# A change to a kernel

A Trainium2 kernel in raw Bass. Each change is traced through the code before it is run; then its result is given, and at the end why.

## The inputs

The reference program's inputs, by name, type and shape:

~~~text
x: float32 [4, 512, 256]
fside_16xSxS_0: float32 [16, 512, 512]
cond_64: float32 [4, 64]
mask_BxS_bk0: bool [4, 512]
mask_BxS_bf1: bool [4, 512]
L0_cond_g_in: float32 [256]
L0_cond_null_attn_bias: float32 [16]
L0_cond_Wq: float32 [256, 1024]
L0_cond_Wkv: float32 [256, 128]
L0_cond_Wo: float32 [1024, 256]
L0_cond_g_out: float32 [256]
L0_ffn_weight: float32 [256, 256]
L1_cond_g_norm: float32 [256]
L1_cond_Wq: float32 [256, 1024]
L1_cond_Wkv: float32 [256, 128]
L1_cond_q_scale: float32 [64]
L1_cond_k_scale: float32 [64]
L1_cond_null_attn_bias: float32 [16]
L1_cond_w0: float32 [1, 256]
L1_cond_b0: float32 [256]
L1_cond_g0: float32 [256]
L1_cond_w1: float32 [256, 256]
L1_cond_b1: float32 [256]
L1_cond_g1: float32 [256]
L1_cond_w2: float32 [256, 16]
L1_cond_b2: float32 [16]
L1_cond_Wout: float32 [1024, 256]
L1_cond_g_out: float32 [256]
L1_ffn_w_router: float32 [256, 8]
L1_ffn_w1: float32 [8, 256, 1024]
L1_ffn_w2: float32 [8, 1024, 256]
L1_ffn_bias: float32 [1, 1, 256]
L2_cond_wt: float32 [8, 256]
L2_cond_wg: float32 [8, 64]
L2_cond_w_gate: float32 [8, 256, 128]
L2_cond_w_up: float32 [8, 256, 128]
L2_cond_w_down: float32 [8, 128, 256]
L2_cond_sw_gate: float32 [256, 256]
L2_cond_sw_up: float32 [256, 256]
L2_cond_sw_down: float32 [256, 256]
L2_ffn_Wr: float32 [256, 8]
L2_ffn_W1: float32 [8, 256, 1024]
L2_ffn_W2: float32 [8, 1024, 256]
L3_cond_g_norm: float32 [256]
L3_cond_Wq: float32 [256, 1024]
L3_cond_Wkv: float32 [256, 128]
L3_cond_q_scale: float32 [64]
L3_cond_k_scale: float32 [64]
L3_cond_null_attn_bias: float32 [16]
L3_cond_w0: float32 [1, 256]
L3_cond_b0: float32 [256]
L3_cond_g0: float32 [256]
L3_cond_w1: float32 [256, 256]
L3_cond_b1: float32 [256]
L3_cond_g1: float32 [256]
L3_cond_w2: float32 [256, 16]
L3_cond_b2: float32 [16]
L3_cond_Wout: float32 [1024, 256]
L3_cond_g_out: float32 [256]
L3_ffn_gate_w: float32 [8, 256]
L3_ffn_w1: float32 [8, 256, 512]
L3_ffn_w2: float32 [8, 512, 256]
L3_ffn_w3: float32 [8, 256, 512]
~~~

## The kernel

This version passes the check below. Parts that the changes do not touch are left out, as marked.

~~~python
from contextlib import ExitStack, contextmanager
import concourse.bass as bass
from concourse import mybir
F32 = mybir.dt.float32
BF16 = mybir.dt.bfloat16
I32 = mybir.dt.int32
U8 = mybir.dt.uint8
ALU = mybir.AluOpType
ACT = mybir.ActivationFunctionType
AX = mybir.AxisListType
ds = bass.ds
P = 128
B, S, D = 4, 512, 256
T = B * S
NT = T // P
QT = S // P
KD = D // P
H, DH = 16, 64
# ... lines 19 to 23 left out
class Memory:
# ... lines 25 to 40 left out
    def sem(self, name):
        self.semaphores.append(self.nc.alloc_semaphore(name=f"{self.prefix}_{name}"))
        return self.semaphores[-1]
# ... lines 44 to 66 left out
def row(ap_1d, partitions=P):
    n = ap_1d.shape[0]
    return ap_1d.rearrange("(a n) -> a n", a=1).to_broadcast([partitions, n])
def make_constants(nc, c, x):
    with ExitStack() as stack:
        m = Memory(nc, stack, "const")
        filled = m.sem("filled")
        done = m.sem("done")
# ... lines 75 to 79 left out
        def _(pool):
            pool.memset(c.ident[:], 0.0).then_inc(filled, 1)
# ... lines 82 to 86 left out
            pool.affine_select(out=c.ident[:], in_=c.ident[:], compare_op=ALU.not_equal, fill=1.0, base=0,
# ... lines 88 to 91 left out
def relative_bias(nc, c, layers):
    with ExitStack() as stack:
# ... lines 94 to 106 left out
        loaded = [m.sem(f"loaded{j}") for j in J]
        rev_stored = [m.sem(f"rev_stored{j}") for j in J]
        names = "dist_made link mv_ready rooting rstd_ready pre_ready act_ready t_ready t_copied h_ready o_ready row_ready".split()
        (dist_made, link_s, mv_ready, rooting, rstd_ready, pre_ready, act_ready, t_ready, t_copied, h_ready, o_ready, row_ready) = (m.sem(x) for x in names)
# ... lines 111 to 195 left out
        def _(pe):
            for n in range(2):
                for j in J:
# ... lines 199 to 201 left out
                    for k in range(KD):
                        for t in range(QT):
                            last = nc.tensor.transpose(t_ps[j][:, k, t * P:(t + 1) * P], act[j][:, t, k * P:(k + 1) * P], c.ident[:])
# ... lines 205 to 218 left out
NULLS = 2 * DH + H
def attention_inputs(nc, c, l, w, cond, mask, stack, block):
# ... lines 221 to 224 left out
    wq = m.sb("wq", [P, KD, H * DH])
# ... lines 226 to 228 left out
    null_k, nsq, nn = m.sb("null_k", [P, DH]), m.sb("nsq", [P, DH]), m.sb("nn", [P, 1])
    qs, ks = m.sb("qs", [P, DH]), m.sb("ks", [P, DH])
    stats, mv = m.sb("stats", [P, B, QT, 6]), m.sb("mv", [P, B, QT, 2])
    xn = c.h
    kf, ksq, kn = m.sb("kf", [P, B, QT, DH]), m.sb("ksq", [P, QT, DH]), m.sb("kn", [P, B, QT])
    kdup = [m.sb(f"kdup{n}", [P, QT, 2, DH]) for n in range(2)]
    sq = [m.sb(f"sq{n}", [P, H, DH]) for n in range(2)]
    q_sb = [m.sb(f"q_sb{n}", [P, H, DH]) for n in range(4)] if cosine else None
# ... lines 237 to 241 left out
    (loaded, cleared, link_s, xn_ready, xt_ready, xt_copied, kv_ready, kv_read, kdup_ready, kt_ready, kt_copied, wn_ready) = (m.sem(s) for s in names)
    names = "mv_ready rooting rstd_ready null_summed null_floored null_root k_summed k_floored k_root q_summed q_floored q_root".split()
    (mv_ready, rooting, rstd_ready, null_summed, null_floored, null_root, k_summed, k_floored, k_root, q_summed, q_floored, q_root) = (m.sem(s) for s in names)
    names = "q_ready q_copied q_squared q_kept qt_ready qt_copied_a qt_copied_v nsn_scaled nsn_ready".split()
    (q_ready, q_copied, q_squared, q_kept, qt_ready, qt_copied_a, qt_copied_v, nsn_scaled, nsn_ready) = (m.sem(s) for s in names)
# ... lines 247 to 249 left out
    def _(sp):
# ... lines 251 to 255 left out
        sp.dma_start(wkv[:, :, 0:2 * DH], w["Wkv"].rearrange("(k p) n -> p k n", p=P)).then_inc(loaded, 16)
        sp.dma_start(wq[:], w["Wq"].rearrange("(k p) n -> p k n", p=P)).then_inc(loaded, 16)
        for n in range(2):
            sp.dma_start(mask_w[DH * n:DH * n + 1, :], mask.rearrange("b s -> (b s)").rearrange("(a n) -> a n", a=1)).then_inc(loaded, 16)
# ... lines 260 to 292 left out
    def _(dve):
# ... lines 294 to 298 left out
        def null_and_mask():
# ... lines 300 to 307 left out
            for n in range(2):
                at = slice(DH * n, DH * n + 1)
# ... lines 310 to 314 left out
            flat = wq[:].rearrange("p k (h d) -> p (k h) d", d=DH)
            pair = null_k[:].unsqueeze(1).to_broadcast([P, H, DH])
            for k in range(KD):
                link(nc.vector.scalar_tensor_tensor(out=sq[k][:], in0=flat[:, H * k:H * (k + 1), :], scalar=-1.0 if cosine else -DH ** -0.5, in1=pair,
                                                    op0=ALU.mult, op1=ALU.mult))
                nc.vector.tensor_reduce(wkv[:, k, 2 * DH:], sq[k][:], AX.X, ALU.add).then_inc(wn_ready, 1)
# ... lines 321 to 339 left out
        def keys(b):
            dve.wait_ge(kv_read, 3 * (b + 1))
            if cosine:
                dve.wait_ge(k_root, b + 1)
                link(nc.vector.tensor_tensor(kf[:, b, :, :], kf[:, b, :, :], kn[:, b, :].unsqueeze(2).to_broadcast([P, QT, DH]), ALU.mult))
            if b >= 2:
                dve.wait_ge(kt_ready, b - 1)
            for n in range(2):
                if cosine:
                    nc.vector.tensor_tensor(kdup[b % 2][:, :, n, :], kf[:, b, :, :], ks[:].unsqueeze(1).to_broadcast([P, QT, DH]), ALU.mult).then_inc(kdup_ready, 1)
                else:
                    nc.vector.tensor_scalar(kdup[b % 2][:, :, n, :], kf[:, b, :, :], DH ** -0.5, None, ALU.mult).then_inc(kdup_ready, 1)
# ... lines 352 to 354 left out
        def keep_q(t):
            dve.wait_ge(q_copied, t + 1)
            dve.wait_ge(q_root, t + 1)
            nc.vector.tensor_tensor(q_sb[t % 4][:], q_sb[t % 4][:], qn[:, t, :].unsqueeze(2).to_broadcast([P, H, DH]), ALU.mult).then_inc(q_kept, 1)
# ... lines 359 to 395 left out
    def _(a):
        def take_xt(b):
            a.wait_ge(xt_ready, b + 1)
            for k in range(KD):
                nc.scalar.activation(c.xt[:, k, S * b:S * (b + 1)], x_ps[:, k, :], ACT.Copy, scale=g[:, k:k + 1]).then_inc(xt_copied, 1)
        def take_kv(b):
            a.wait_ge(kv_ready, b + 1)
            kv = x_ps[:].rearrange("p k s -> p (k s)").rearrange("p (k s) -> p k s", k=KD)[:, :, 0:2 * NULLS].rearrange("p k (t n) -> p k t n", n=NULLS)
            nc.scalar.activation(kf[:, b, :, :].rearrange("p (k t) d -> p k t d", k=KD), kv[:, :, :, 0:DH], ACT.Copy).then_inc(kv_read, 1)
            nc.scalar.activation(c.v[:, QT * b:QT * (b + 1), :].rearrange("p (k t) d -> p k t d", k=KD), kv[:, :, :, DH:2 * DH], ACT.Copy).then_inc(kv_read, 1)
            nc.scalar.activation(c.nsn[:, b, :, :].rearrange("p (k t) d -> p k t d", k=KD), kv[:, :, :, 2 * DH:], ACT.Copy).then_inc(kv_read, 1)
        def take_kt(b):
            a.wait_ge(kt_ready, b + 1)
            nc.scalar.activation(c.kt[:, b, :], x_ps[:, 0, :], ACT.Copy).then_inc(kt_copied, 1)
        def take_q(t):
# ... lines 411 to 414 left out
            nc.scalar.activation(q_sb[t % 4][:].rearrange("p h d -> p (h d)"), flat, ACT.Copy).then_inc(q_copied, 1)
# ... lines 416 to 420 left out
        def turned_q(t):
            a.wait_ge(qt_ready, t + 1)
            nc.scalar.activation(c.qt[:, :, P * t:P * (t + 1)], qt_ps[:], ACT.Copy).then_inc(qt_copied_a, 1)
        def take_qt(n):
            b, i = wide_q[n]
            a.wait_ge(q_ready, n + 1)
            nc.scalar.activation(c.qt[:, i, S * b:S * (b + 1)], q_ps[n // 2 % 2][:, n % 2, :], ACT.Copy).then_inc(qt_copied_a, 1)
# ... lines 428 to 458 left out
    def _(pe):
        def turn_x(b):
# ... lines 461 to 463 left out
            for k in range(KD):
                for t in range(QT):
                    last = nc.tensor.transpose(x_ps[:, k, t * P:(t + 1) * P], xn[:, QT * b + t, k * P:(k + 1) * P], c.ident[:])
# ... lines 467 to 476 left out
        def turn_k(b):
# ... lines 478 to 481 left out
            for t in range(QT):
                last = nc.tensor.transpose(x_ps[:, 0, t * P:(t + 1) * P], kdup[b % 2][:, t, :, :].rearrange("p n d -> p (n d)"), c.ident[:])
            last.then_inc(kt_ready, 1)
        def project_q(t):
            if t >= 2:
                pe.wait_ge(q_copied, t - 1)
                pe.wait_ge(q_squared, t - 1)
            for n in range(2):
                for k in range(KD):
                    last = nc.tensor.matmul(q_ps[t % 2][:, n, :], c.xt[:, k, P * t:P * (t + 1)], wq[:, k, S * n:S * (n + 1)], start=(k == 0), stop=(k == KD - 1))
            last.then_inc(q_ready, 1)
        def turn_q(t):
            pe.wait_ge(q_kept, t + 1)
            if t:
                pe.wait_ge(qt_copied_a, t)
            for i in range(HP):
                last = nc.tensor.transpose(qt_ps[:, i, :], q_sb[t % 4][:, 2 * i:2 * i + 2, :].rearrange("p h d -> p (h d)"), c.ident[:])
            last.then_inc(qt_ready, 1)
        def project_qt(n):
            b, i = wide_q[n]
            if n >= 4:
                pe.wait_ge(qt_copied_v if n % 2 else qt_copied_a, n // 2 - 1)
            for k in range(KD):
                last = nc.tensor.matmul(q_ps[n // 2 % 2][:, n % 2, :], wq[:, k, P * i:P * (i + 1)], c.xt[:, k, S * b:S * (b + 1)], start=(k == 0), stop=(k == KD - 1))
            last.then_inc(q_ready, 1)
        pe.wait_ge(loaded, 16 * n_loads)
        turn_x(0)
        for b in range(B):
            pe.wait_ge(xt_copied, KD * (b + 1))
            if cosine:
                for j in range(QT):
                    t = QT * b + j
                    project_q(t)
                    if j == 0:
                        project_kv(b)
                    if j == 2 and b + 1 < B:
                        turn_x(b + 1)
                    if j == 3:
                        turn_k(b)
                    if t >= 2:
                        turn_q(t - 2)
            else:
                for i in range(HP):
                    project_qt(HP * b + i)
                    if i == 1:
                        project_kv(b)
                    if i == 4 and b + 1 < B:
                        turn_x(b + 1)
                    if i == 7:
                        turn_k(b)
        if cosine:
            for t in (NT - 2, NT - 1):
                turn_q(t)
def rounds(engine, n, one):
    one(0, True, False)
    with engine.Fori(1, n - 1) as i:
        one(i, False, False)
    one(n - 1, False, True)
def counted(engine, value):
    return value if isinstance(value, int) else engine.to_reg(value)
def attention(nc, c, l, bias_of, causal_select):
    cosine = l != 0
    ORDER = (0, 3, 1, 2)
    NG = HP * QT
    NP = NG * B
    ROUND = QT * B
    LAG = 3
    with ExitStack() as stack:
        m = Memory(nc, stack, f"att{l}")
        if cosine:
            bias = [[m.sb(f"bias{n}{hh}", [P, S]) for hh in range(2)] for n in range(2)]
        else:
            bias = [[[m.sb(f"bias{n}{hh}{q}", [P, P * (q + 1)]) for q in range(QT)] for hh in range(2)] for n in range(2)]
        sc = [c.h[:, QT * n:QT * (n + 1), :].rearrange("p t d -> p (t d)").rearrange("p (h s) -> p h s", h=2) for n in range(4)]
        pr = [m.sb(f"pr{n}", [P, 2, S]) for n in range(3)]
        pt = [m.sb(f"pt{n}", [P, 2 * S]) for n in range(4)]
        nmax, rsum, rinv = (m.sb(x, [P, B, QT, H]) for x in ("nmax", "rsum", "rinv"))
        rexp = m.sb("rexp", [P, B, 2, DH])
        rb_sb = m.sb("rb_sb", [P, B, P])
        s_ps = [[m.ps(f"s_ps{n}{hh}", [P, S]) for hh in range(2)] for n in range(2)]
        pt_ps = m.ps("pt_ps", [P, 2, 2 * QT, DH])
# ... lines 563 to 585 stand in the diff
                sp.wait_ge(c.bands_stored, 32)
            for i in range(HP):
                if i >= 2:
                    sp.wait_ge(s_read, 2 * ROUND * (i - 1))
                if cosine:
                    for hh in range(2):
                        sp.dma_start(bias[i % 2][hh][:], bias_of(i, hh)).then_inc(bias_loaded[i % 2][0], 16)
                else:
                    for q in ORDER:
                        for hh in range(2):
                            sp.dma_start(bias[i % 2][hh][q][:], bias_of(i, hh, q)).then_inc(bias_loaded[i % 2][q], 16)
        @block.gpsimd
        def _(pool):
            def select(i, q):
                if causal_select:
                    pool.wait_ge(bias_loaded[i % 2][q], 32 * (i // 2 + 1))
                    for hh in range(2):
                        diag = bias[i % 2][hh][q][:, P * q:P * (q + 1)]
                        pool.affine_select(out=diag, in_=diag, compare_op=ALU.is_ge, fill=NEG, base=0,
                                           pattern=[[-1, P]], channel_multiplier=1).then_inc(bias_ready, 1)
            for q in ORDER[0:2]:
                select(0, q)
            for G in range(NG):
                if G + 2 < NG:
                    i, q, _ = steps[B * (G + 2)]
                    select(i, q)
                pool.wait_ge(s_read, 2 * B * (G + 1))
                pool.tensor_tensor(group_ap(c.p_null, G), group_ap(nmax, G), group_ap(c.nsn, G), ALU.subtract).then_inc(null_less, 1)
                pool.wait_ge(null_ready, G + 1)
                pool.wait_ge(p_ready, 2 * B * (G + 1))
                pool.tensor_tensor(group_ap(rsum, G), group_ap(rsum, G), group_ap(c.p_null, G), ALU.add).then_inc(sum_ready, 1)
                pool.wait_ge(rinv_ready, G + 1)
                if G:
                    pool.wait_ge(rb_ready, G)
                pool.tensor_copy(rexp[:], group_ap(rinv, G).unsqueeze(3).to_broadcast([P, B, 2, DH])).then_inc(rexp_ready, 1)
                pool.tensor_tensor(group_ap(c.p_null, G), group_ap(c.p_null, G), group_ap(rinv, G), ALU.mult).then_inc(null_out, 1)
            pool.wait_ge(null_out, NG)
        @block.vector
        def _(dve):
            def largest(p):
                i, q, b = steps[p]
                n = P * (q + 1)
                if p % B == 0:
                    if causal_select:
                        dve.wait_ge(bias_ready, 2 * (p // B + 1))
                    elif p % ROUND == 0:
                        dve.wait_ge(bias_loaded[i % 2][0], 32 * (i // 2 + 1))
                for hh in range(2):
                    h = 2 * i + hh
                    dve.wait_ge(s_ready, 2 * p + hh + 1)
                    if p >= 4:
                        dve.wait_ge(p_ready, 2 * (p - 4) + hh + 1)
# ... lines 638 to 647 stand in the diff
            def put_out(G):
                i, q, _ = steps[B * G]
                dve.wait_ge(rb_copied, G + 1)
                dve.wait_ge(pv_done, B * (G + 1))
                nc.vector.tensor_tensor(c.out_t[:, i, :].rearrange("p (b q s) -> p b q s", b=B, q=QT)[:, :, q, :],
                                        o_ps[:], rb_sb[:], ALU.mult).then_inc(out_ready, 1)
            largest(0)
# ... lines 655 to 661 stand in the diff
                if p % B == 2 and p > B:
                    put_out(p // B - 1)
            dve.wait_ge(out_ready, NG)
        @block.scalar
        def _(a):
            def exponentials(p):
                i, q, b = steps[p]
                n = P * (q + 1)
# ... lines 670 to 687 stand in the diff
                    a.wait_ge(out_ready, G)
                nc.scalar.activation(rb_sb[:], rb_ps[:], ACT.Copy).then_inc(rb_copied, 1)
            for p in range(NP + 4):
                if p < NP:
# ... lines 692 to 698 stand in the diff
        @block.tensor
        def _(pe):
            def scores(p):
                i, q, b = steps[p]
                n = P * (q + 1)
                tok = slice(S * b + P * q, S * b + P * (q + 1))
                for hh in range(2):
                    d = slice(DH * hh, DH * (hh + 1))
                    if p >= 2:
                        pe.wait_ge(s_read, 2 * (p - 2) + hh + 1)
                    nc.tensor.matmul(s_ps[p % 2][hh][:, 0:n], c.ones_b[d, :], c.kmask[d, b, 0:n], start=True, stop=False)
                for hh in range(2):
                    d = slice(DH * hh, DH * (hh + 1))
# ... lines 712 to 727 stand in the diff
                    pe.wait_ge(rb_copied, G)
                for b in range(B):
                    last = nc.tensor.transpose(rb_ps[:, b, :], rexp[:, b, :, :].rearrange("p n d -> p (n d)"), c.ident[:])
# ... lines 731 to 737 stand in the diff
                    for hh in range(2):
                        last = nc.tensor.matmul(o_ps[DH * hh:DH * (hh + 1), b, :], c.v[:, QT * b + kb, :],
                                                pt[p % 4][:, P * ((q + 1) * hh + kb):P * ((q + 1) * hh + kb + 1)], start=(kb == 0), stop=(kb == q))
                last.then_inc(pv_done, 1)
            scores(0)
            scores(1)
            for p in range(NP + 4):
                if p + 2 < NP:
                    scores(p + 2)
                if p < NP:
                    turn(p)
                if p % B == 1 and p > B:
                    turn_sums(p // B - 1)
                if LAG <= p < NP + LAG:
                    values(p - LAG)
def attention_output(nc, c, l, w_out, g_out, cond, later, stack, block):
    m = Memory(nc, stack, f"out{l}")
    wo = m.sb("wo", [P, HP, D])
    g = m.sb("g", [P, D])
    null_v = m.sb("null_v", [P, 1])
    null_cols = m.sb("null_cols", [P, HP, H])
    null_w = m.sb("null_w", [H, D])
    pn_t = m.sb("pn_t", [H, 2, S])
    yn = m.sb("yn", [P, 2, QT, D])
    stats, mv = m.sb("stats", [P, QT, 6]), m.sb("mv", [P, QT, 2])
    y_ps = [m.ps(f"y_ps{n}", [P, QT, D]) for n in range(2)]
    two_banks = m.ps("two_banks", [P, KD, S])
    pn_ps, nw_ps = two_banks[:, 0, :], two_banks[:, 1, 0:D]
    loaded, cleared, cols_ready, nw_ready, nw_copied = (m.sem(x) for x in ("loaded", "cleared", "cols_ready", "nw_ready", "nw_copied"))
    pn_ready, pn_copied, y_ready, yn_ready, h_ready, link_s = (m.sem(x) for x in ("pn_ready", "pn_copied", "y_ready", "yn_ready", "h_ready", "link"))
    mv_ready, rooting, rstd_ready = m.sem("mv_ready"), m.sem("rooting"), m.sem("rstd_ready")
    @block.sync
    def _(sp):
        sp.dma_start(wo[:], w_out.rearrange("(c p) n -> p c n", p=P)).then_inc(loaded, 16)
        sp.dma_start(g[:], row(g_out)).then_inc(loaded, 16)
        for n in range(2):
            sp.dma_start(null_v[DH * n:DH * (n + 1), :], cond[1:2, :].rearrange("a d -> d a")).then_inc(loaded, 16)
        for dst, src, semaphore in later:
            sp.dma_start(dst, src).then_inc(semaphore, 16)
    @block.gpsimd
    def _(pool):
        pool.memset(null_cols[:], 0.0).then_inc(cleared, 1)
        pool.wait_ge(loaded, 64)
        for b in range(B):
            pool.wait_ge(mv_ready, QT * (b + 1))
            inverse_root(pool, c, mv[:, :, 1], ALU.add, EPS, rooting, b + 1, rstd_ready)
            pool.wait_ge(yn_ready, QT * (b + 1))
            pool.tensor_tensor(c.h[:, QT * b:QT * (b + 1), :], yn[:, b % 2, :, :], g[:].unsqueeze(1).to_broadcast([P, QT, D]),
                               ALU.mult).then_inc(h_ready, 1)
        pool.wait_ge(h_ready, B)
    @block.scalar
    def _(a):
        a.wait_ge(nw_ready, 1)
        nc.scalar.activation(null_w[:], nw_ps[0:H, :], ACT.Copy).then_inc(nw_copied, 1)
        for b in range(B):
            a.wait_ge(pn_ready, b + 1)
            if b >= 2:
                a.wait_ge(y_ready, b - 1)
            nc.scalar.activation(pn_t[:, b % 2, :], pn_ps[0:H, :], ACT.Copy).then_inc(pn_copied, 1)
    @block.vector
    def _(dve):
        linked = [0]
        def link(ins):
            linked[0] += 1
            ins.then_inc(link_s, 1)
            dve.wait_ge(link_s, linked[0])
        dve.wait_ge(loaded, 64)
        dve.wait_ge(cleared, 1)
        flat = null_cols[:].rearrange("p c h -> p (c h)")
        for n in range(2):
            rows = slice(DH * n, DH * (n + 1))
            nc.vector.tensor_copy(flat[rows, n:n + (H + 2) * (HP - 1) + 1:H + 2], null_v[rows, :].to_broadcast([DH, HP])).then_inc(cols_ready, 1)
        for b in range(B):
            dve.wait_ge(y_ready, b + 1)
            for t in range(QT):
                nc.vector.bn_stats(stats[:, t, :], y_ps[b % 2][:, t, :]).then_inc(link_s, 1)
            linked[0] += QT
            dve.wait_ge(link_s, linked[0])
            for t in range(QT):
                nc.vector.bn_aggr(mv[:, t, :], stats[:, t, :]).then_inc(mv_ready, 1)
# ... lines 818 to 824 left out
    def _(pe):
# ... lines 826 to 830 left out
        for b in range(B):
            if b >= 1:
                pe.wait_ge(pn_copied, b)
            for q in range(QT):
                last = nc.tensor.transpose(pn_ps[0:H, P * q:P * (q + 1)], c.p_null[:, b, q, :], c.ident[:])
# ... lines 836 to 848 left out
class TernaryLinear:
    def __init__(self, nc, c, weight, stack):
# ... lines 851 to 856 left out
        names = "loaded part_ready sum_ready w_ready wt_ready wt_copied ht_ready ht_copied y_ready x_ready link".split()
        (self.loaded, self.part_ready, self.sum_ready, self.w_ready, self.wt_ready, self.wt_copied, self.ht_ready, self.ht_copied,
         self.y_ready, self.x_ready, self.link_s) = (m.sem(x) for x in names)
    def prepare(self, block):
# ... lines 861 to 866 left out
        def _(dve):
# ... lines 868 to 874 left out
            dve.wait_ge(self.sum_ready, 1)
# ... lines 876 to 881 left out
        def _(pe):
            pe.wait_ge(self.part_ready, 1)
            nc.tensor.matmul(self.s_ps[:], c.ones_f[:], part[:], start=True, stop=True).then_inc(self.sum_ready, 1)
    def apply(self, block, h_ready, h_ps, y_ps, y_read):
# ... lines 886 to 894 left out
        def _(a):
            a.wait_ge(self.wt_ready, 1)
            for k in range(KD):
                nc.scalar.activation(w_t[:, k, :], h_ps[:, k, 0:D], ACT.Copy).then_inc(self.wt_copied, 1)
            for b in range(B):
# ... lines 900 to 902 left out
                for k in range(KD):
                    nc.scalar.activation(h_t[:, b % 2, k, :], h_ps[:, k, :], ACT.Copy).then_inc(self.ht_copied, 1)
        @block.tensor
        def _(pe):
            pe.wait_ge(self.w_ready, 1)
            for k in range(KD):
                for o in range(KD):
                    last = nc.tensor.transpose(h_ps[:, k, P * o:P * (o + 1)], w[:, o, P * k:P * (k + 1)], c.ident[:])
            last.then_inc(self.wt_ready, 1)
            pe.wait_ge(self.wt_copied, KD)
            for b in range(B):
# ... lines 914 to 916 left out
                for k in range(KD):
                    for t in range(QT):
                        last = nc.tensor.transpose(h_ps[:, k, P * t:P * (t + 1)], c.h[:, QT * b + t, P * k:P * (k + 1)], c.ident[:])
# ... lines 920 to 932 left out
def shared(nc, stack):
    c = Shared()
    m = Memory(nc, stack, "all")
    c.ident, c.ones_f, c.minus_half = m.sb("ident", [P, P]), m.sb("ones_f", [P, P]), m.sb("minus_half", [P, 1])
    c.before, c.ones_b = m.sb("before", [P, P], BF16), m.sb("ones_b", [P, P], BF16)
# ... lines 938 to 940 left out
    c.x_loaded, c.bands_stored, c.rows_cleared = m.sem("x_loaded"), m.sem("bands_stored"), m.sem("rows_cleared")
    return c
def attention_memory(nc, stack, c, l):
    m = Memory(nc, stack, f"mem{l}")
    c.kt = m.sb("kt", [P, B, S])
    c.v = m.sb("v", [P, NT, DH])
# ... lines 947 to 950 left out
def band_bias(band):
    def bias_of(i, hh):
        return band[i * 2 + hh, :, :]
# ... lines 954 to 960 left out
def route(nc, c, mx, src, w_router, sorted_rows, r, ahead, stack, block, after=None, beside=None, cond=None, w_cond=None):
# ... lines 962 to 964 left out
    g_t, wg_t = m.sb("g_t", [DH, B]), m.sb("wg_t", [DH, E])
# ... lines 966 to 983 left out
    (loaded, iota_ready, iota_f, wt_ready, wr_ready, xt_ready, xt_copied, logits_ready, lg_ready, exp_ready, sel_ready, rank_ready,
     pos_ready, link_s) = (m.sem(x) for x in names)
# ... lines 986 to 1016 left out
    def _(a):
        if mx.by_rows:
            a.wait_ge(wt_ready, 1)
            nc.scalar.activation(wr[:], w_ps, ACT.Copy).then_inc(wr_ready, 1)
        for b in range(B):
            for k in range(KD):
                a.wait_ge(xt_ready, KD * b + k + 1)
                nc.scalar.activation(c.xt[:, k, S * b:S * (b + 1)], x_ps[k][:], ACT.Copy).then_inc(xt_copied, 1)
# ... lines 1025 to 1029 left out
    def _(pe):
        if mx.by_rows:
            pe.wait_ge(loaded, 16 * n_loads)
            for k in range(KD):
                last = nc.tensor.transpose(w_ps[:, k, :], wr_rows[:, P * k:P * (k + 1)], c.ident[0:E, 0:E])
            last.then_inc(wt_ready, 1)
        for b in range(B + 1):
            if b < B:
                if after is not None:
                    pe.wait_ge(after[0], after[1] * QT * (b + 1))
                for k in range(KD):
                    if b >= 1:
                        pe.wait_ge(xt_copied, KD * (b - 1) + k + 1)
                    for t in range(QT):
                        last = nc.tensor.transpose(x_ps[k][:, P * t:P * (t + 1)], src[:, QT * b + t, P * k:P * (k + 1)], c.ident[:])
                    last.then_inc(xt_ready, 1)
            if b >= 1:
# ... lines 1047 to 1051 left out
                for t in range(QT * (b - 1), QT * b):
# ... lines 1053 to 1055 left out
                    if cond is not None:
                        last = nc.tensor.matmul(l_ps[:, t, :], g_t[:, b - 1:b].to_broadcast([DH, P]), wg_t[:], start=False, stop=True)
# ... lines 1058 to 1140 left out
class CapacityWeights:
    def __init__(self, nc, stack, mx, w1, w2):
# ... lines 1143 to 1145 left out
        self.w1_loaded, self.w2_loaded = ([m.sem(f"{x}_loaded{n}") for n in range(2)] for x in ("w1", "w2"))
# ... lines 1147 to 1150 left out
def experts_by_capacity(nc, c, mx, cw, sorted_rows, expert_rows, r, func, bias=None):
# ... lines 1152 to 1154 left out
    with ExitStack() as stack:
# ... lines 1156 to 1163 left out
        xs_loaded = [m.sem(f"xs_loaded{n}") for n in range(2)]
        bias_sb = m.sb("bias", [P, D]) if bias is not None else None
        names = "xt_ready xt_copied h_ready hid_ready y_ready y_copied bias_loaded prepared".split()
        (xt_ready, xt_copied, h_ready, hid_ready, y_ready, y_copied, bias_loaded, prepared) = (m.sem(x) for x in names)
# ... lines 1168 to 1209 left out
        def _(pe):
            def turn(i, n):
                pe.wait_ge(xs_loaded[n], i * 16 + 16)
                for k in range(KD):
                    pe.wait_ge(xt_copied, i * (2 * KD) + KD * n + 1)
                    for t in range(CT):
                        last = nc.tensor.transpose(x_ps[k][:, P * t:P * (t + 1)], xs[n][:, t, P * k:P * (k + 1)], c.ident[:])
# ... lines 1217 to 1280 left out
class TileWeights:
    def __init__(self, nc, stack, mx, weights):
# ... lines 1283 to 1287 left out
        self.loaded = m.sem("loaded")
        self.loads = [(t[:], w.rearrange("e (k p) f -> p (e k) f", p=P), self.loaded)
                      for t, w in zip((self.wa, self.wb, self.wd), weights)]
def experts_by_tile(nc, c, mx, tw, sorted_rows, expert_rows, r):
# ... lines 1292 to 1295 left out
    with ExitStack() as stack:
# ... lines 1297 to 1309 left out
        xs_loaded = [m.sem(f"xs_loaded{n}") for n in range(G)]
# ... lines 1311 to 1313 left out
        (xt_ready, xt_copied, ab_ready, act_ready, lin_ready, hid_ready, ht_ready, ht_copied, y_ready, y_copied) = (m.sem(x) for x in names)
# ... lines 1315 to 1318 left out
        def _(sp):
# ... lines 1320 to 1323 left out
            with sp.Fori(0, R - 1) as i:
                for n in range(G):
                    turned = sp.to_reg(i * G + n + 1)
                    sp.wait_ge(xt_ready, 1)
                    sp.wait_ge(xt_ready, turned)
# ... lines 1329 to 1340 left out
        def _(pe):
            def expert_of(t):
                return pe.value_load(r.owner[0:1, ds(t, 1)], min_val=0, max_val=E - 1)
            def turn_x(i, n, first):
                pe.wait_ge(xs_loaded[n % G], i * 16 + 16 * (n // G + 1))
                for k in range(KD):
                    last = nc.tensor.transpose(x_ps[:, k, :], xs[n % G][:, P * k:P * (k + 1)], c.ident[:])
# ... lines 1348 to 1355 left out
            def turn_hidden(i, n, first):
                pe.wait_ge(hid_ready, i * G + n + 1)
                for f in range(FC):
                    last = nc.tensor.transpose(t_ps[:, f, :], hid[n % 2][:, P * f:P * (f + 1)], c.ident[:])
# ... lines 1360 to 1382 left out
        def _(a):
            def one(i, first, last):
                for n in range(G + (2 if last else 0)):
                    if n < G:
# ... lines 1387 to 1391 left out
                        nc.scalar.activation(act[n % 2][:], a_ps[n % 2][:, 0:F], ACT.Copy if mx.gate else ACT.Silu).then_inc(act_ready, 1)
                    if n < G + 1 and not (first and n < 1):
# ... lines 1394 to 1397 left out
                        nc.scalar.activation(hid_t[v % 2][:], t_ps[:], ACT.Copy).then_inc(ht_copied, 1)
                    if not (first and n < 2):
# ... lines 1400 to 1403 left out
                        nc.scalar.activation(ys[v % G][:], y_ps[v % 2][:], ACT.Copy).then_inc(y_copied, 1)
# ... lines 1405 to 1429 left out
def combine(nc, c, mx, expert_rows, r, start, dst, stack, block, rows=None):
# ... lines 1431 to 1433 left out
    cleared, added = m.sem("cleared"), m.sem("added")
# ... lines 1435 to 1458 left out
class SharedExpert:
    def __init__(self, nc, c, w_gate, w_up, w_down, stack):
# ... lines 1461 to 1469 left out
        (self.loaded, self.gu_ready, self.act_ready, self.lin_ready, self.hid_ready, self.ht_ready, self.ht_copied, self.y_ready,
         self.h_ready) = (m.sem(x) for x in names)
# ... lines 1472 to 1474 left out
    def tensor(self, pe):
        nc = self.nc
        for t in range(NT + 2):
# ... lines 1478 to 1485 left out
            if 1 <= t <= NT:
# ... lines 1487 to 1490 left out
                for f in range(KD):
                    last = nc.tensor.transpose(self.t_ps[:, f, :], self.hid[v % 2][:, P * f:P * (f + 1)], self.c.ident[:])
# ... lines 1493 to 1501 left out
    def scalar(self, a):
        nc = self.nc
        for t in range(NT + 2):
            if t < NT:
# ... lines 1506 to 1508 left out
                nc.scalar.activation(self.act[t % 2][:], self.gu_ps[t % 2][:, 0, :], ACT.Copy).then_inc(self.act_ready, 1)
            if 1 <= t <= NT:
# ... lines 1511 to 1513 left out
                nc.scalar.activation(self.hid_t[(t - 1) % 2][:], self.t_ps[:], ACT.Copy).then_inc(self.ht_copied, 1)
# ... lines 1515 to 1538 left out
def clear_rows(nc, c, rows):
    with ExitStack() as stack:
        m = Memory(nc, stack, "clr")
        zeroed = m.sem("zeroed")
# ... lines 1543 to 1557 left out
def build(nc, d, out):
# ... lines 1559 to 1569 left out
    with ExitStack() as stack:
# ... lines 1571 to 1597 left out
        attend(0, w, d["mask_BxS_bk0"], lambda i, hh, q: given[i * 2 + hh, P * q:P * (q + 1), 0:P * (q + 1)],
# ... lines 1599 to 1631 left out
        with ExitStack() as inner:
# ... lines 1633 to 1637 left out
            with stage(nc) as (stack, block):
                added, per_tile = combine(nc, c, f3, done, r, c.x, c.x, stack, block)
                out_stored = Memory(nc, stack, "end").sem("out_stored")
# ... lines 1641 to 1663 left out
~~~

## The check

Each version is built for the chip and then run in the instruction-level simulator with its race detector on. The run must end, and the outputs must be finite and agree with the reference within bounds. A version can fail by a data race, a semaphore race, a deadlock, NaN or inf, wrong values, a read of memory that it has not written, or a refusal by the build. The simulator fills memory that was never written with NaN and refuses most reads of bytes that still belong to an earlier tile.

## Change 1, to the kernel above

~~~diff
--- before.py
+++ after.py
@@ -563,23 +563,22 @@
         o_ps = m.ps("o_ps", [P, B, P])
         rb_ps = m.ps("rb_ps", [P, B, P])
         bias_loaded = [[m.sem(f"bias_loaded{n}{q}") for q in range(1 if cosine else QT)] for n in range(2)]
-        names = ("bias_ready s_ready s_read p_ready pt_ready pt_copied pv_done null_less null_ready sum_ready rinv_ready rexp_ready "
+        names = ("bias_ready s_ready s_read p_ready pv_done null_less null_ready sum_ready rinv_ready rexp_ready "
                  "rb_ready rb_copied out_ready null_out").split()
-        (bias_ready, s_ready, s_read, p_ready, pt_ready, pt_copied, pv_done, null_less, null_ready, sum_ready, rinv_ready, rexp_ready,
+        (bias_ready, s_ready, s_read, p_ready, pv_done, null_less, null_ready, sum_ready, rinv_ready, rexp_ready,
          rb_ready, rb_copied, out_ready, null_out) = (m.sem(x) for x in names)
         block = stack.enter_context(nc.Block())
+        pt_ready, pt_copied = ([m.sem(f"{x}{hh}") for hh in range(2)] for x in ("pt_ready", "pt_copied"))
         steps = [(i, q, b) for i in range(HP) for q in ORDER for b in range(B)]
         def bias_ap(i, q, hh):
             return bias[i % 2][hh][:, P * (QT - 1 - q):S] if cosine else bias[i % 2][hh][q][:]
-        def turned(p):
-            blocks = 2 * (steps[p][1] + 1)
-            return (pt[p % 4][:, 0:P * blocks].rearrange("p (c n s) -> p c n s", n=2, s=DH),
-                    pt_ps[:, :, 0:blocks, :].rearrange("p n c s -> p c n s"))
+        def turned(p, hh):
+            k = steps[p][1] + 1
+            return (pt[p % 4][:, P * k * hh:P * k * (hh + 1)].rearrange("p (c n s) -> p c n s", n=2, s=DH),
+                    pt_ps[:, :, QT * hh:QT * hh + k, :].rearrange("p n c s -> p c n s"))
         def group_ap(tile, G):
             i, q, _ = steps[B * G]
             return tile[:, :, q, 2 * i:2 * i + 2]
-        def taken_by_vector(p):
-            return steps[p][1] == 0 or p % 2 == 1
         @block.sync
         def _(sp):
             if cosine:
@@ -638,10 +637,10 @@
                     nc.vector.tensor_tensor_reduce(sc[p % 4][:, hh, 0:n], s_ps[p % 2][hh][:, 0:n], bias_ap(i, q, hh), -1.0, c.nsn[:, b, q, h:h + 1],
                                                    ALU.add, ALU.min, nmax[:, b, q, h:h + 1]).then_inc(s_read, 1)
             def take_pt(p):
-                dve.wait_ge(pt_ready, 2 * (p + 1))
+                dve.wait_ge(pt_ready[1], 2 * (p + 1))
                 if p >= 4:
                     dve.wait_ge(pv_done, p - 3)
-                nc.vector.tensor_copy(*turned(p)).then_inc(pt_copied, 1)
+                nc.vector.tensor_copy(*turned(p, 1)).then_inc(pt_copied[1], 1)
             def invert(G):
                 dve.wait_ge(sum_ready, G + 1)
                 nc.vector.reciprocal(group_ap(rinv, G), group_ap(rsum, G)).then_inc(rinv_ready, 1)
@@ -655,7 +654,7 @@
             for p in range(NP + 4):
                 if p + 1 < NP:
                     largest(p + 1)
-                if 1 <= p <= NP and taken_by_vector(p - 1):
+                if 1 <= p <= NP:
                     take_pt(p - 1)
                 if p % B == 0 and p:
                     invert(p // B - 1)
@@ -670,18 +669,18 @@
                 for hh in range(2):
                     h = 2 * i + hh
                     a.wait_ge(s_read, 2 * p + hh + 1)
-                    if p >= 3 and hh == 0:
-                        a.wait_ge(pt_ready, 2 * (p - 2))
+                    if p >= 3:
+                        a.wait_ge(pt_ready[hh], 2 * (p - 2))
                     nc.scalar.activation(pr[p % 3][:, hh, 0:n], sc[p % 4][:, hh, 0:n], ACT.Exp, scale=-1.0, bias=nmax[:, b, q, h:h + 1],
                                          accum_out=rsum[:, b, q, h:h + 1]).then_inc(p_ready, 1)
             def null_keys(G):
                 a.wait_ge(null_less, G + 1)
                 nc.scalar.activation(group_ap(c.p_null, G), group_ap(c.p_null, G), ACT.Exp).then_inc(null_ready, 1)
             def take_pt(p):
-                a.wait_ge(pt_ready, 2 * (p + 1))
+                a.wait_ge(pt_ready[0], 2 * (p + 1))
                 if p >= 4:
                     a.wait_ge(pv_done, p - 3)
-                nc.scalar.activation(*turned(p), ACT.Copy).then_inc(pt_copied, 1)
+                nc.scalar.activation(*turned(p, 0), ACT.Copy).then_inc(pt_copied[0], 1)
             def take_rb(G):
                 a.wait_ge(rb_ready, G + 1)
                 if G:
@@ -692,7 +691,7 @@
                     exponentials(p)
                 if p < NP and p % B == B - 1:
                     null_keys(p // B)
-                if 1 <= p <= NP and not taken_by_vector(p - 1):
+                if 1 <= p <= NP:
                     take_pt(p - 1)
                 if p % B == 2 and p > B:
                     take_rb(p // B - 1)
@@ -712,16 +711,16 @@
                     nc.tensor.matmul(s_ps[p % 2][hh][:, 0:n], c.qt[d, i, tok], c.kt[d, b, 0:n], start=False, stop=True).then_inc(s_ready, 1)
             def turn(p):
                 q = steps[p][1]
-                if p:
-                    pe.wait_ge(pt_copied, p)
                 for hh in range(2):
+                    if p:
+                        pe.wait_ge(pt_copied[hh], p)
                     pe.wait_ge(p_ready, 2 * p + hh + 1)
                     for kb in range(q + 1):
                         for n in range(2):
                             d = slice(DH * n, DH * (n + 1))
-                            last = nc.tensor.transpose(pt_ps[:, n, (q + 1) * hh + kb, :], pr[p % 3][d, hh, P * kb:P * (kb + 1)], c.ident[d, d])
-                            if hh == 1 and kb == q:
-                                last.then_inc(pt_ready, 1)
+                            last = nc.tensor.transpose(pt_ps[:, n, QT * hh + kb, :], pr[p % 3][d, hh, P * kb:P * (kb + 1)], c.ident[d, d])
+                            if kb == q:
+                                last.then_inc(pt_ready[hh], 1)
             def turn_sums(G):
                 pe.wait_ge(rexp_ready, G + 1)
                 if G:
@@ -731,7 +730,8 @@
                 last.then_inc(rb_ready, 1)
             def values(p):
                 _, q, b = steps[p]
-                pe.wait_ge(pt_copied, p + 1)
+                for hh in range(2):
+                    pe.wait_ge(pt_copied[hh], p + 1)
                 if b == 0 and p:
                     pe.wait_ge(out_ready, p // B)
                 for kb in range(q + 1):
~~~

### Trace

**Step 1. The hunks in order.**
- Hunk 1: `pt_ready` and `pt_copied` become pairs indexed by `hh`. `turned(p, hh)` selects one head: SBUF columns `P*k*hh : P*k*(hh+1)` of `pt[p % 4]`, PSUM blocks `QT*hh : QT*hh + k` of `pt_ps`. `taken_by_vector` is removed.
- Hunk 2: VectorE `take_pt` waits on `pt_ready[1]`, copies head 1, increments `pt_copied[1]`.
- Hunk 3: VectorE calls `take_pt` on every step.
- Hunk 4: `exponentials` waits on `pt_ready[hh]` for both heads; ScalarE `take_pt` waits on `pt_ready[0]`, copies head 0, increments `pt_copied[0]`.
- Hunk 5: ScalarE calls `take_pt` on every step.
- Hunk 6: `turn` waits on `pt_copied[hh]` per head, writes block `QT*hh + kb`, increments `pt_ready[hh]` per head.
- Hunk 7: `values` waits on both `pt_copied[hh]`.

**Step 2. Layout of `pt_ps`.** The declaration is `m.ps("pt_ps", [P, 2, 2 * QT, DH])`, shape [128, 2, 8, 64]. The body of `m.ps` is left out, so the default dtype is not printed. It can be bounded: `s_ps` is [P, 512] from the same default and receives non-transpose matmuls, which write fp32 on trn2. In fp32 each `n` slice is 8 × 64 × 4 = 2048 bytes, one bank. The bank count agrees: `s_ps` 4, `pt_ps` 2, `o_ps` 1, `rb_ps` 1, total 8. So the bank is chosen by `n`. Within a bank, head 0 occupies bytes 0..1023 (blocks 0..3) and head 1 bytes 1024..2047 (blocks 4..7). Both heads live in both banks, on all 128 partitions.

**Step 3. Shapes and values.** For q = 3, k = 4: head 1 writes `pt` columns 512..1023 from blocks 4..7, 2 × 4 × 64 = 512 elements on each side. For q = 0, k = 1: head 0 takes columns 0..127 from block 0, head 1 columns 128..255 from block 4. `values` reads column `P * ((q + 1) * hh + kb)`, which equals `P*k*hh + P*kb`. The indices match, and every block read was written by a transpose of the same step. Operands stay PSUM to SBUF on ScalarE and VectorE, which is legal.

**Step 4. Semaphore counts.** `if kb == q: last.then_inc(pt_ready[hh], 1)` sits inside the `n` loop, so each head adds 2 per step. After step p each `pt_ready[hh]` is 2(p+1): 2 at p = 0, 130 at p = 64, 256 at p = 127 (HP = 8 from `2 * i + hh` over 16 heads, NP = 8 × 4 × 4 = 128). The waits use `2 * (p + 1)`. `pt_copied[hh]` gains 1 per step from one engine only; `turn(p)` needs p and `values(p)` needs p+1. Each semaphore has a single incrementing engine, so no wait can be met by a foreign increment. Two semaphores are added per `attention` call; the total cannot be formed from the printed lines.

**Step 5. Reuse of `pr[p % 3]`.** `exponentials(3)`, head hh, overwrites `pr[0][:, hh]` after `pt_ready[hh] >= 2`, meaning both final transposes of step 0 for that head are complete. The Trainium skill, "TensorE: Matmul & The Clock Gate", states that matmuls complete in program order, so the earlier transposes of that head are complete too. The overwrite is ordered per head.

**Step 6. Can the waits cycle?** PE at p = 1 runs `scores(3)`, needing `s_read >= 3, 4` from `largest(1)`, then `turn(1)`, needing `pt_copied[0] >= 1` and `p_ready >= 3`. ScalarE at p = 1 runs `exponentials(1)` then `take_pt(0)`, needing `pt_ready[0] >= 2` from `turn(0)`. VectorE at p = 1 runs `largest(2)`, needing `scores(2)` issued at PE's p = 0, then `take_pt(0)`. For p = 10, `take_pt(9)` needs `pv_done >= 6` from `values(5)`, issued at PE's p = 8. `take_pt(127)` runs at p = 128 and `values(127)` at p = 130. Each engine already ran `take_pt` at this position for some steps, and every wait points backwards. No cycle arises.

**Step 7. ScalarE's read against TensorE's head 1 writes in the same step.** In `turn(0)`, q = 0: head 0 transposes write `pt_ps[:, 0, 0, :]` and `pt_ps[:, 1, 0, :]`, and `pt_ready[0]` reaches 2. TensorE then waits `p_ready >= 2` and writes `pt_ps[:, 0, 4, :]` and `pt_ps[:, 1, 4, :]`. ScalarE's `take_pt(0)` reads `pt_ps[:, :, 0:1, :]`, both banks, after `a.wait_ge(pt_ready[0], 2)` only. Does another wait order it behind the head 1 transposes? Before it ScalarE runs `exponentials(1)`, waiting `s_read >= 3, 4`. Those come from `largest(1)`, which depends on `scores(1)`, issued before `turn(0)`. The `pt_ready[hh]` wait applies only from p = 3, and then to step p−3. In the other direction, TensorE's head 1 writes of step 0 wait on no copy, because of `if p:`. For later steps head 1 waits on `pt_copied[1]`, VectorE's counter. Nothing orders the ScalarE read and the TensorE write, and they share both banks on all four quadrants.

**Step 8. Do disjoint columns save it?** The Trainium skill, "PSUM — Partial Sum Buffer", states that two engines on one bank × quadrant collide whether or not the columns are disjoint, reads against reads included, and that guarding must be by bank × quadrant rather than by address. The access of step 7 is therefore a bank conflict. In the earlier code the single `pt_ready` fired after head 1 and `pe.wait_ge(pt_copied, p)` preceded all writes, which kept the two banks exclusive; both guards are now per head.

**Step 9. Further pairs on the same banks.** ScalarE `take_pt(0)` and VectorE `take_pt(0)` both read the two banks with no semaphore between them. `turn(1)` head 0 writes block 0 after `pt_copied[0] >= 1` alone, while VectorE may still be reading block 4; VectorE's `take_pt(0)` stands behind `largest(2)`, and `p_ready >= 3` does not depend on it. Both are unordered same-bank pairs, recurring at every step.

**Step 10. Remaining places.** `pt[p % 4]` receives disjoint SBUF columns from two engines, each after `pv_done >= p - 3`, and `values` waits for both copies. That closes the SBUF side.

**Step 11. Forecast.** Shapes, counts and byte-level ordering hold, and no deadlock appears. The missing order on the two `pt_ps` banks exists on every schedule from step p = 0 of the first attention call. The race detector is expected to report a PSUM bank conflict. The residual chance of passing rests on the detector judging by bytes only.

Verdict before the run: it fails with a data race (chance of passing: 7 in 100).

### Result

The version failed with a data race.

~~~text
PsumBankConflict: PSUM bank conflict (core 0): Activation READ(att0_pt_ps) and the earlier PE WRITE(att0_pt_ps) both use PSUM bank 4, partitions 0-31, and nothing orders them: the earlier instruction is PE instruction #211 and engine Activation is only synchronized with PE instructions through #210.
Prior Instruction I-4066 :  PE Matmult wait:S[att0_p_ready]>=2 out=[dt.float32@att0_pt_ps_set+256:[[1024, 128], [1, 64]]] in=[dt.float32@all_ident_set:[[128, 64], [1, 64]], dt.float32@att0_pr0_set+512:[[1024, 64], [1, 128]]] start_tensor_calc=True stop_tensor_calc=True is_transpose=True tile_size=(64, 128) tile_position=(0, 0)  update:S[att0_pt_ready1]++1
Current Instruction I-2754 : ACT Activation wait:S[att0_pt_ready0]>=2 out=[dt.float32@att0_pt0_set:[[1024, 128], [1, 128]]] in=[dt.float32@att0_pt_ps_set:[[1024, 128], [512, 2], [1, 64]], 0, 1, 0] func=ActivationFunctionType.Copy  update:S[att0_pt_copied0]++1
~~~

## Trying a fix

Step 7 found this: PE #211 increments `pt_ready1` while `take_pt(0)` waits only for `pt_ready0>=2`, and both use bank 4. Step 9's pairs share it. Each head needs its own bank; full-height transposes avoid putting two row tiles into that bank.

~~~diff
--- before.py
+++ after.py
@@ -560,5 +560,5 @@
         rb_sb = m.sb("rb_sb", [P, B, P])
         s_ps = [[m.ps(f"s_ps{n}{hh}", [P, S]) for hh in range(2)] for n in range(2)]
-        pt_ps = m.ps("pt_ps", [P, 2, 2 * QT, DH])
+        pt_ps = m.ps("pt_ps", [P, 2, S])
         o_ps = m.ps("o_ps", [P, B, P])
         rb_ps = m.ps("rb_ps", [P, B, P])
@@ -575,6 +575,5 @@
         def turned(p, hh):
             k = steps[p][1] + 1
-            return (pt[p % 4][:, P * k * hh:P * k * (hh + 1)].rearrange("p (c n s) -> p c n s", n=2, s=DH),
-                    pt_ps[:, :, QT * hh:QT * hh + k, :].rearrange("p n c s -> p c n s"))
+            return pt[p % 4][:, P * k * hh:P * k * (hh + 1)], pt_ps[:, hh, 0:P * k]
         def group_ap(tile, G):
             i, q, _ = steps[B * G]
@@ -638,5 +637,5 @@
                                                    ALU.add, ALU.min, nmax[:, b, q, h:h + 1]).then_inc(s_read, 1)
             def take_pt(p):
-                dve.wait_ge(pt_ready[1], 2 * (p + 1))
+                dve.wait_ge(pt_ready[1], p + 1)
                 if p >= 4:
                     dve.wait_ge(pv_done, p - 3)
@@ -671,5 +670,5 @@
                     a.wait_ge(s_read, 2 * p + hh + 1)
                     if p >= 3:
-                        a.wait_ge(pt_ready[hh], 2 * (p - 2))
+                        a.wait_ge(pt_ready[hh], p - 2)
                     nc.scalar.activation(pr[p % 3][:, hh, 0:n], sc[p % 4][:, hh, 0:n], ACT.Exp, scale=-1.0, bias=nmax[:, b, q, h:h + 1],
                                          accum_out=rsum[:, b, q, h:h + 1]).then_inc(p_ready, 1)
@@ -678,5 +677,5 @@
                 nc.scalar.activation(group_ap(c.p_null, G), group_ap(c.p_null, G), ACT.Exp).then_inc(null_ready, 1)
             def take_pt(p):
-                a.wait_ge(pt_ready[0], 2 * (p + 1))
+                a.wait_ge(pt_ready[0], p + 1)
                 if p >= 4:
                     a.wait_ge(pv_done, p - 3)
@@ -717,9 +716,6 @@
                     pe.wait_ge(p_ready, 2 * p + hh + 1)
                     for kb in range(q + 1):
-                        for n in range(2):
-                            d = slice(DH * n, DH * (n + 1))
-                            last = nc.tensor.transpose(pt_ps[:, n, QT * hh + kb, :], pr[p % 3][d, hh, P * kb:P * (kb + 1)], c.ident[d, d])
-                            if kb == q:
-                                last.then_inc(pt_ready[hh], 1)
+                        last = nc.tensor.transpose(pt_ps[:, hh, P * kb:P * (kb + 1)], pr[p % 3][:, hh, P * kb:P * (kb + 1)], c.ident[:])
+                    last.then_inc(pt_ready[hh], 1)
             def turn_sums(G):
                 pe.wait_ge(rexp_ready, G + 1)
~~~

Each head now has one 2 KiB bank, written by TensorE and read by one engine under that head's two semaphores, so all three unordered pairs disappear. A full transpose yields the same 128 query columns as the two halves, and PSUM stays at eight banks. `pt_ready[hh]` now rises once per step, matching `p + 1` and `p - 2`. The remaining risk is an ordering elsewhere that the old shared counters supplied. Chance of passing: 90 in 100.

The patched version passed the check.

The run confirms one bank per head with the order inside each head's handshake; it was not run on a chip. The patch cures the fault and keeps the per-head split between ScalarE and VectorE. It gives up the two half-height transposes on separate row tiles. Separate banks are not the only cure that the rule allows: waits that order every pair on the shared banks would serve too (not run). The row-tile reason for full-height transposes was not tested alone.

## Why change 1 failed

The deciding rule comes from the Trainium skill, "PSUM — Partial Sum Buffer": two engines that access one bank and quadrant at the same time collide even at disjoint columns.

Before the change, the single `pt_ready` was complete only after both heads' transposes, one engine copied each step, and `pe.wait_ge(pt_copied, p)` stood before every write from step 1 on. A chip would likely raise `PSUM_COLLISION` and return wrong reads whenever the two accesses overlap (not run).

The trace in hindsight. The forecast was right. Steps 7 and 8 decided it and hold: step 7 found the unordered pair, and step 8 supplied the bank rule. Step 2 inferred fp32 without the body of `m.ps`; the message confirms `dt.float32` and a step of 512 elements for `n`. Step 4 derived HP = 8 without its definition and left the semaphore total open; the kernel built, so that total fits. Step 11's doubt is settled: the detector does not judge by bytes only. The message names one pair, so the failing run does not show the pairs of step 9; the patched version does not order those pairs but puts the two accesses of each in different banks.

To carry over. When the evacuation of a PSUM tile is split between engines or its semaphores are made finer, map each index of the tile to its bank. Two engines that use one bank and quadrant need an order between their accesses, whatever the columns, reads against reads included; for instance, a read waits for the writes before it, and the next write waits for the read. Where no such order is wanted, give them different banks or different quadrants.
